# A change to a kernel

A Trainium2 kernel in raw Bass for eight cores. Each change is traced through the code before it is run; then its result is given, and at the end why.

## The inputs

From the reference program:

~~~python
kernel_name = 'mk_seq_preln_d1_jaxref_1024_0ae786'
def setup_inputs(seed: int = 0):
    np.random.seed(seed)
    _w = jnp.asarray
    def _L0_attn_setup():
        import jax, jax.numpy as jnp
        import numpy as np
        DIMS = 1024
        STATE = 2 * DIMS
        EPS = 1e-08
        def _rmsnorm(v, scale):
            d = v.shape[-1]
            n = jnp.sqrt(jnp.sum(v * v, axis=-1, keepdims=True)) * d ** (-0.5)
            return scale * v / (n + EPS)
        key = jax.random.key(seed)
        ks = jax.random.split(key, 5)
        x = jax.random.normal(ks[0], (4, 2048, DIMS), dtype=jnp.float32)
        ls_scale = jnp.ones((DIMS // 2,), dtype=jnp.float32)
        rs_scale = jnp.ones((DIMS // 2,), dtype=jnp.float32)
        split_scale = jnp.full((DIMS,), 0.1, dtype=jnp.float32)
        sk = (1.0 / DIMS) ** 0.5
        Wk = jax.random.uniform(ks[1], (DIMS, STATE), jnp.float32, -sk, sk)
        Wugg = jax.random.uniform(ks[2], (DIMS, 3 * STATE), jnp.float32, -sk, sk)
        so = (1.0 / STATE) ** 0.5
        Wout = jax.random.uniform(ks[3], (STATE, DIMS), jnp.float32, -so, so)
        return {'x': x, 'ls_scale': ls_scale, 'rs_scale': rs_scale, 'split_scale': split_scale, 'Wk': Wk, 'Wugg': Wugg, 'Wout': Wout}
    _L0_attn_in = _L0_attn_setup()
    def _L0_ffn_setup():
        import jax, jax.numpy as jnp
        import numpy as np
        D_MODEL, D_FF, N_EXPERTS, TOP_K = (1024, 4096, 4, 2)
        B, S = (4, 2048)
        key = jax.random.key(seed)
        ks = jax.random.split(key, 7)
        s_r = 1.0 / np.sqrt(D_MODEL)
        s_f = 1.0 / np.sqrt(D_FF)
        return {'x': jax.random.normal(ks[0], (B, S, D_MODEL), dtype=jnp.float32), 'Wr': jax.random.uniform(ks[1], (D_MODEL, N_EXPERTS), jnp.float32, -s_r, s_r), 'br': jnp.zeros((N_EXPERTS,), jnp.float32), 'W1': jax.random.uniform(ks[2], (N_EXPERTS, D_MODEL, D_FF), jnp.float32, -s_r, s_r), 'b1': jax.random.uniform(ks[3], (N_EXPERTS, D_FF), jnp.float32, -s_r, s_r), 'W2': jax.random.uniform(ks[4], (N_EXPERTS, D_FF, D_MODEL), jnp.float32, -s_f, s_f), 'b2': jax.random.uniform(ks[5], (N_EXPERTS, D_MODEL), jnp.float32, -s_f, s_f)}
    _L0_ffn_in = _L0_ffn_setup()
    _d = {
        "L0_attn_x": _L0_attn_in["x"],
        "L0_attn_ls_scale": _L0_attn_in["ls_scale"],
        "L0_attn_rs_scale": _L0_attn_in["rs_scale"],
        "L0_attn_split_scale": _L0_attn_in["split_scale"],
        "L0_attn_Wk": _L0_attn_in["Wk"],
        "L0_attn_Wugg": _L0_attn_in["Wugg"],
        "L0_attn_Wout": _L0_attn_in["Wout"],
        "L0_ffn_Wr": _L0_ffn_in["Wr"],
        "L0_ffn_br": _L0_ffn_in["br"],
        "L0_ffn_W1": _L0_ffn_in["W1"],
        "L0_ffn_b1": _L0_ffn_in["b1"],
        "L0_ffn_W2": _L0_ffn_in["W2"],
        "L0_ffn_b2": _L0_ffn_in["b2"],
    }
    _x0 = _d["L0_attn_x"]
    _d["L0_attn_x"] = jax.random.normal(jax.random.fold_in(jax.random.key(seed), 1), (8, 4096, 1024), dtype=_x0.dtype)
    del _x0
    return _d
~~~

## The kernel

This version passes the check below. Parts that the changes do not touch are left out, as marked.

~~~python
import contextlib
import numpy as np
import concourse.bass as bass
import concourse.mybir as mybir
from concourse.bass_utils import run_bass_kernel_spmd
F32 = mybir.dt.float32
BF16 = mybir.dt.bfloat16
I32 = mybir.dt.int32
AF = mybir.ActivationFunctionType
ALU = mybir.AluOpType
AX = mybir.AxisListType
D = 1024
S = 4096
# ... lines 14 to 16 left out
T = 512
MT = 4
KC = 8
NCH = S // T
NT = S // 128
JF = 32
# ... lines 23 to 25 left out
         + [(1, c, j) for c in range(NCH) for j in range(8, 16)])
UNIT = {u: i for i, u in enumerate(UNITS)}
# ... lines 28 to 39 stand in the diff
GOFF = [4 + 4 * NF + sum(GS[:k]) for k in range(NG)]
P0 = [{"E": 0, "F": 4 + 4 * k, "G": GOFF[min(k, NG - 1)]}[kind] for kind, k in ORDER]
NTL = 4 + 4 * NF + sum(GS)
TC = [sum(PT[:b]) for b in range(NP + 1)]
CAP = 6144
NSLOT = NE * CAP
PAD = S
R = 12
SLOT = (8, 9, 10, 11, 0, 1, 2, 3, 4, 5, 6, 7)
LN_EPS = 1e-5
# ... lines 50 to 60 stand in the diff
    def wait(self):
        if self.at is not None:
            self.eng.wait_ge(self.sem[self.at], self.n[self.at])
    def inc(self, instr, name):
        instr.then_inc(self.sem[name], 1)
        self.n[name] = self.n.get(name, 0) + 1
        self.at = name
def gate_value(i, w):
# ... lines 69 to 74 stand in the diff
    if i == 1:
        return [(1, 0), (1, 1)]
# ... lines 77 to 79 left out
        return [(i // 8 + 1, i % 8 - 1)]
    return []
# ... lines 82 to 90 stand in the diff
    return 6 + f % 2 if b == 0 else 4 * ((b + 1) % 2) + f
def build_program():
# ... lines 93 to 107 left out
    sW1 = nc.dram_tensor("sW1", [NE, 8, 128, KC, 512], BF16, kind="Internal").ap()
# ... lines 109 to 121 left out
    with contextlib.ExitStack() as stack:
        E = stack.enter_context
        idb = E(nc.sbuf_tensor("idb", [128, 128], BF16))
        tri = E(nc.sbuf_tensor("tri", [128, 128], BF16))
        ones = E(nc.sbuf_tensor("ones", [128, 128], BF16))
        sc_sb = E(nc.sbuf_tensor("sc_sb", [128, KC], F32))
# ... lines 128 to 148 left out
        aa = E(nc.sbuf_tensor("aa", [128, NT], F32))
        bb = E(nc.sbuf_tensor("bb", [128, NT], F32))
        bn2 = E(nc.sbuf_tensor("bn2", [128, 2, 2, 6], F32))
        mv2 = E(nc.sbuf_tensor("mv2", [128, NT, 2], F32))
        ve = E(nc.sbuf_tensor("ve", [128, NT], F32))
        r2 = E(nc.sbuf_tensor("r2", [128, NT], F32))
        nb2 = E(nc.sbuf_tensor("nb2", [128, NT], F32))
        lraw = E(nc.sbuf_tensor("lraw", [128, NT, 3], F32))
# ... lines 157 to 159 left out
        d2 = E(nc.sbuf_tensor("d2", [128, MT], F32))
# ... lines 161 to 164 left out
        rc = E(nc.sbuf_tensor("rc", [128, NE], F32))
        cmb = E(nc.sbuf_tensor("cmb", [128, 2, NE], BF16))
# ... lines 167 to 172 stand in the diff
        kmax = E(nc.sbuf_tensor("kmax", [128, 1], F32))
        oh = E(nc.sbuf_tensor("oh", [128, NE], F32))
# ... lines 175 to 196 left out
        xnT = phase_a.enter_context(nc.sbuf_tensor("xnT", [128, 2, KC, T], BF16))
# ... lines 198 to 213 left out
        lsrs = early.enter_context(nc.sbuf_tensor("lsrs", [128, 2, KC], F32))
# ... lines 215 to 228 left out
        pb = [E(nc.psum_tensor(f"pb{i}", [128, 512], F32)) for i in range(8)]
        pbb = [pb[i][:].bitcast(BF16) for i in range(8)]
        sem = {n: E(nc.semaphore(n)) for n in SEMS}
# ... lines 232 to 238 left out
        def wait_piece_used(eng, n):
            b, i = n // 16, n % 16
            if i < 8:
                eng.wait_ge(sem["p_1"], JF * b + 4 * i + 4)
            else:
# ... lines 244 to 246 left out
                else:
                    eng.wait_ge(sem["p_2"], 2 * TC[b] + (h + 1) * PT[b])
        def sync_program(sp):
            def load_x(c):
                b = c % 2
                if c >= 2:
                    sp.wait_ge(sem["v_x1"], c - 1)
# ... lines 254 to 260 stand in the diff
                sp.wait_ge(sem["p_a"], 4 * ((LAST0[c + 6] if c < 2 else UNIT[(1, c - 2, 15)]) + 1))
                if c < 2:
                    sp.wait_ge(sem[f"st_xn{c % 2}"], 64)
                sp.dma_start(out=xnT[:, c % 2].rearrange("p k t -> p (k t)"),
                             in_=sxn[c].rearrange("p k t -> p (k t)")).then_inc(sem[f"l_xn{c % 2}"], 16)
            def store_outs(c):
                sp.wait_ge(sem["v_o"], LAST0[c] + 1)
                sp.dma_start(out=souts[c].rearrange("p m j t -> p (m j t)"),
                             in_=ost[:, c % 2].rearrange("p m j t -> p (m j t)")).then_inc(sem[f"st_o{c % 2}"], 16)
            def load_xr(t):
                if t >= 4:
                    sp.wait_ge(sem["v_dot"], t - 3)
                    sp.wait_ge(sem["a_hi"], t - 3)
                    sp.wait_ge(sem[f"st_y{t % 4}"], 16 * (t // 4))
                sp.dma_start(out=xr[:, t % 4, :], in_=x_t[t]).then_inc(sem[f"l_xr{t % 4}"], 16)
            def load_om(t):
                c = t // MT
                if t >= 3:
                    sp.wait_ge(sem["p_o"], t - 2)
# ... lines 280 to 286 stand in the diff
            load_x(2)
            store_xnT(0)
            load_x(3)
            store_xnT(1)
            sp.wait_ge(sem["v_set"], 15)
# ... lines 292 to 297 left out
            for c in range(2, NCH):
# ... lines 299 to 302 left out
                if c == NCH - 1:
                    sp.wait_ge(sem["v_x1"], NCH)
                    sp.wait_ge(sem["p_t1"], 4 * NCH)
# ... lines 306 to 312 left out
            sp.wait_ge(sem["v_wrd"], 1)
# ... lines 314 to 318 left out
            def load_b1(b, e):
                sp.dma_start(out=b1c[:, b % 2, :], in_=b1s[:, e * JF:(e + 1) * JF]).then_inc(sem[f"l_b1{b % 2}"], 16)
# ... lines 321 to 323 left out
            def load_piece(b, i, e):
                n = 16 * b + i
                if n >= R:
                    wait_piece_used(sp, n - R)
                src = sW1[e, i] if i < 8 else sW2[e, i - 8]
                sp.dma_start(out=wa[:, SLOT[n % R], :], in_=src.rearrange("p k c -> p (k c)")
                             ).then_inc(sem[f"l_r{n % R}"], 16)
# ... lines 331 to 341 left out
            with sp.register("e0") as r:
                for c in range(1, NCH):
                    if c + 1 < NCH:
                        load_xnT(c + 1)
                    for m in range(MT):
# ... lines 347 to 349 left out
                        if c == NCH - 1 and m == 0:
                            sp.wait_ge(sem["v_s0"], 1)
# ... lines 352 to 363 left out
                sp.wait_ge(sem["p_o"], NT)
                sp.wait_ge(sem["v_dot"], NT)
                first_pieces(r, 8, 16)
            for b in range(1, NP):
                sp.wait_ge(sem["v_sch"], 1 if b == 1 else 2)
                if b >= 2:
                    sp.wait_ge(sem["a_ge"], JF * (b - 1))
                    sp.wait_ge(sem["v_b2"], TC[b - 1])
                with sp.register(f"e{b}") as r:
                    sp.reg_load(r, schi[0:1, PS[b]:PS[b] + 1])
                    for e in range(NE):
                        with sp.If_eq(r, e):
# ... lines 376 to 381 stand in the diff
            own = Own(gp, sem)
            row_end = gp.to_reg(S - 1)
            half_end = gp.to_reg(S // 2 - 1)
            slot_end = gp.to_reg(NSLOT - 1)
            def wstrip(w, lo, n):
                return wk_p[:, :, lo:lo + n] if w == 0 else wugg_p[:, :, {1: 1, 2: 0, 3: 2}[w], lo:lo + n]
            def load_strip(r, jq, w):
                gp.dma_start(out=wa[:, 4 * r + w, :].rearrange("p (k c) -> p k c", k=KC),
                             in_=wstrip(w, 512 * jq, 512)).then_inc(sem[f"l_w{r}{w}"], 16)
            def load_half(h, w):
                gp.dma_start(out=wa[:, w, :].rearrange("p (k c) -> p k c", k=KC)[:, :, 256 * h:256 * h + 256],
                             in_=wstrip(w, 256 * h, 256)).then_inc(sem[f"l_wh{w}" if h == 0 else f"l_w0{w}"], 16)
            def ln1_roots(c):
                gp.wait_ge(sem["v_s1"], c + 1)
                own.inc(gp.tensor_tensor(yy[:], vv[:], half[:, 0:12], ALU.pow), "g_s1")
                own.inc(gp.tensor_tensor(rr[:], vv[:, 8:12], half[:, 12:16], ALU.pow), "g_own")
                own.wait()
                q = slice(4 * c, 4 * c + 4)
                own.inc(gp.tensor_scalar(aa[:, q], rr[:], 1.0, None, ALU.add), "g_own")
                own.inc(gp.tensor_tensor(bb[:, q], nm[:, q], rr[:], ALU.mult), "g_ab")
                own.wait()
            def ln2_roots(t):
                gp.wait_ge(sem["v_var"], t + 1)
                own.inc(gp.tensor_scalar(ve[:, t:t + 1], mv2[:, t, 1:2], LN_EPS, None, ALU.add), "g_own")
# ... lines 406 to 408 left out
                own.inc(gp.tensor_scalar(nb2[:, t:t + 1], mv2[:, t, 0:1], r2[:, t:t + 1], -1.0, ALU.mult, ALU.mult),
                        "g_r2")
# ... lines 411 to 417 stand in the diff
                    gp.indirect_dma_start(
                        out=stab, out_offset=bass.IndirectOffsetOnAxis(ap=sidx[:, c, k, m:m + 1], axis=0),
                        in_=tabr[:, c, k, m, :], in_offset=None,
                        bounds_check=slot_end, oob_is_err=False).then_inc(sem["st_ta" if c < 4 else "st_tb"], 16)
            def gather_tab(b):
                for n in range(P0[b], P0[b] + PT[b]):
# ... lines 424 to 430 stand in the diff
                    gp.indirect_dma_start(
                        out=xg[b % 2][:, m, :], out_offset=None, in_=sxn2[0:S // 2] if b == 0 else sxn2,
                        in_offset=bass.IndirectOffsetOnAxis(ap=gidx[:, P0[b] + m:P0[b] + m + 1], axis=0),
                        bounds_check=half_end if b == 0 else row_end, oob_is_err=False).then_inc(sem[f"l_xg{b % 2}"], 16)
            def scatter_y(b):
                if b == 0:
                    for i in range(4):
# ... lines 438 to 443 stand in the diff
                        out=y_out, out_offset=bass.IndirectOffsetOnAxis(ap=tabc[:, P0[b] + m, 0:1], axis=0),
                        in_=acc[b % 2][:, m, :], in_offset=None,
                        bounds_check=row_end, oob_is_err=False, compute_op=ALU.add).then_inc(sem["st_sc"], 16)
            def iota(ap, pattern, channel):
                gp.iota(ap, pattern=pattern, base=0, channel_multiplier=channel,
                        allow_small_or_imprecise_dtypes=True).then_inc(sem["g_iota"], 1)
            iota(iii[:], [[-1, 128]], 1)
# ... lines 451 to 459 stand in the diff
            iota(bio[:], [[1, NF]], 0)
# ... lines 461 to 469 stand in the diff
            for c in range(NCH):
                for k in range(2):
                    gp.iota(tabr[:, c, k, :, 0], pattern=[[128, MT]], base=512 * c, channel_multiplier=1
                            ).then_inc(sem["g_iota"], 1)
            n_conv = 0
            for i in range(G1):
                if early_chunk(i) and i % 8 == 3:
                    ln1_roots(early_chunk(i))
                if 8 <= i < 12:
                    gp.wait_ge(sem["v_o"], i + 1)
                    load_strip(2, 2, i - 8)
                if i == LAST0[7] - 4:
# ... lines 482 to 488 stand in the diff
            gp.wait_ge(sem["p_a"], 4 * G1)
# ... lines 490 to 492 left out
            for c in range(NCH):
                for k in range(8):
# ... lines 495 to 501 left out
                    if c == 6 and k == 1:
                        gp.wait_ge(sem["v_s0"], 1)
                        gp.wait_ge(sem["st_ta"], 16 * 8 * 4)
                        gather_tab(0)
# ... lines 506 to 509 left out
                    if k in CASTS1[c]:
                        gp.wait_ge(sem["v_o"], i + 1)
# ... lines 512 to 514 left out
            for t in range(NT - 5, NT):
# ... lines 516 to 519 left out
            gp.wait_ge(sem["v_sch"], 1)
            gp.wait_ge(sem["st_tb"], 16 * 8 * 4)
            gather_tab(1)
            for i in range(2):
                gp.wait_ge(sem[f"st_h{i}"], 16 * NT // 2)
            gather_x(1)
            gp.wait_ge(sem["v_sch"], 2)
            gather_tab(2)
            gp.wait_ge(sem["p_o"], NT)
            for b in range(NP):
# ... lines 530 to 537 stand in the diff
                        n_conv += 1
                scatter_y(b)
            gp.wait_ge(sem["st_sc"], 16 * TC[NP])
        def vector_program(dv):
            own = Own(dv, sem)
            def op(instr, name="v_own", wait=True):
                own.inc(instr, name)
                if wait:
                    own.wait()
            dv.wait_ge(sem["g_iota"], 1)
            op(dv.tensor_single_scalar(idb[:], iii[:], 0.0, ALU.is_equal), "v_set", wait=False)
            op(dv.memset(carry[:, :, 0:1], 1.0), "v_set", wait=False)
            op(dv.memset(carry[:, :, 1:2], 0.0), "v_set", wait=False)
            def set_up():
                dv.wait_ge(sem["g_iota"], 7)
                op(dv.tensor_single_scalar(idf[:], iii[:], 0.0, ALU.is_equal), "v_set", wait=False)
                op(dv.tensor_single_scalar(tri[:], iii[:], 0.0, ALU.is_lt), "v_set", wait=False)
                op(dv.memset(ones[:], 1.0), "v_set", wait=False)
                op(dv.memset(cmb[:, 0, :], 0.0), "v_set", wait=False)
                op(dv.memset(lg[:, :, 0:1], 0.0), "v_set", wait=False)
                op(dv.memset(oh[:], 0.0), "v_set", wait=False)
                op(dv.tensor_single_scalar(cmpm[:, :, 0, :], edif[:, :, 0, :], 0.0, ALU.is_gt), "v_set", wait=False)
                op(dv.tensor_single_scalar(cmpm[:, :, 1, :], edif[:, :, 1, :], 0.0, ALU.is_lt), "v_set", wait=False)
                op(dv.memset(tini[:, :, 0:1], PAD), "v_set", wait=False)
                op(dv.memset(tini[:, :, 1:2], 0), "v_set", wait=False)
                dv.wait_ge(sem["l_br"], 16)
                op(dv.tensor_scalar(brd[:], brb[:, 1:4], brb[:, 0:1], None, ALU.subtract), "v_set")
            def ln1_stats(c, m):
                dv.wait_ge(sem[f"l_x{4 * (c % 2) + m}"], 16 * (c // 2 + 1))
# ... lines 567 to 581 left out
                op(dv.tensor_scalar(vv[:, 8:12], st4[:, 0, :], 0.5, LN_EPS, ALU.mult, ALU.add), "v_s1")
# ... lines 583 to 587 left out
            def ln1_apply(c, m):
                if c >= 2:
                    dv.wait_ge(sem["p_t1"], 4 * (c - 1))
                for h in range(2):
# ... lines 592 to 594 left out
                    op(dv.tensor_scalar(xn1[:, c % 2, m, h * 512:(h + 1) * 512],
                                        xl[:, c % 2, m, h * 512:(h + 1) * 512],
                                        nm[:, 4 * c + m:4 * c + m + 1], g8[:, m, h:h + 1],
                                        ALU.add, ALU.mult), name, wait=False)
            def scan(i):
# ... lines 600 to 603 left out
                dv.wait_ge(sem["a_g"], gate_value(i, 1))
                op(dv.tensor_mul(ut[:, b, :], bank[:, 0:512], ut[:, b, :]), "v_u")
# ... lines 606 to 610 left out
                dv.wait_ge(sem["a_g"], gate_value(i, 3))
# ... lines 612 to 618 left out
                op(dv.scalar_tensor_tensor(ost[:, c % 2, :, j % 8, :],
                                           kh[:, b, 1, 1:T + 1].rearrange("p (m t) -> p m t", m=MT),
                                           -1.0, gob[:, b, :].rearrange("p (m t) -> p m t", m=MT),
                                           ALU.mult, ALU.mult), "v_o", wait=False)
            def router_columns():
                dv.wait_ge(sem["l_wr"], 16)
                wr = xr[:].rearrange("p m d -> p (m d)").rearrange("p (d e) -> p d e", e=NE)
                for e in range(1, NE):
                    op(dv.tensor_sub(wrd[:, e - 1, :], wr[:, :, e], wr[:, :, 0]),
                       "v_wrd" if e == NE - 1 else "v_own", wait=False)
            def ln2_stats(t):
                m, (b0, b1) = t % 4, out_banks(t)
                dv.wait_ge(sem["a_base"], t + 1)
                dv.wait_ge(sem["p_o"], t + 1)
                op(dv.tensor_add(xr[:, m, 0:512], xr[:, m, 0:512], pb[b0][:, 0:512]), wait=False)
                op(dv.tensor_add(xr[:, m, 512:1024], xr[:, m, 512:1024], pb[b1][:, 0:512]), "v_add")
# ... lines 635 to 642 left out
            def route_masks(c):
# ... lines 644 to 663 left out
                op(dv.tensor_add(cmb[:, (c + 1) % 2, :], cmb[:, c % 2, :], rc[:]), "v_mk", wait=False)
                op(dv.reduce_sum(l2[:], sel[:, 0], axis=AX.X))
                if c >= 1:
                    dv.wait_ge(sem["a_w"], 2 * c)
                op(dv.tensor_sub(d2[:], l2[:], mx[:]), "v_d2")
# ... lines 669 to 686 left out
            def schedule_full():
                op(dv.scalar_tensor_tensor(nrem[:], oh[:], -512.0, cnt[:, 1, :], ALU.mult, ALU.add))
                op(dv.scalar_tensor_tensor(st_e[:], oh[:], 512.0, eoff[:, 0, :], ALU.mult, ALU.add), wait=False)
# ... lines 690 to 707 left out
            def schedule_ends():
# ... lines 709 to 712 left out
                op(dv.scalar_tensor_tensor(nrem[:], tk[:], -512.0, nrem[:], ALU.mult, ALU.add), wait=False)
                op(dv.scalar_tensor_tensor(st_e[:], tk[:], 512.0, st_e[:], ALU.mult, ALU.add))
                op(dv.tensor_tensor(ktg[:], nrem[:].unsqueeze(2).broadcast_to([128, NE, 12]), kt1[:], ALU.is_gt))
                op(dv.reduce_sum(kk[:], ktg[:], axis=AX.X))
                op(dv.scalar_tensor_tensor(kk[:], kk[:], 4.0, eio[:], ALU.mult, ALU.add))
                for s, n in enumerate(GS):
# ... lines 719 to 721 left out
                    op(dv.scalar_tensor_tensor(ejk[:], ohg[:], 1.0, eio[:], ALU.mult, ALU.mult,
                                               accum_out=esl[:, 1 + f:2 + f]))
                    op(dv.scalar_tensor_tensor(ejk[:], ohg[:], 1.0, st_e[:], ALU.mult, ALU.mult,
                                               accum_out=sl[:, f:f + 1]))
                    op(dv.scalar_tensor_tensor(st_e[:], ohg[:], 128.0 * n, st_e[:], ALU.mult, ALU.add), wait=False)
                    op(dv.scalar_tensor_tensor(kk[:], ohg[:], -4.0 * n, kk[:], ALU.mult, ALU.add))
                    op(dv.tensor_max(kk[:], kk[:], eio[:]), wait=False)
# ... lines 729 to 737 stand in the diff
                kc = KC // t
                bank = pbb[t2_bank(b, f)]
                dv.wait_ge(sem["p_x"], TC[b] + f + 1)
                op(dv.tensor_copy(xT[:, kc * f:kc * f + kc, 0:128 * t],
                                  bank[:, 0:1024].rearrange("p (k t) -> p k t", k=kc)), "v_xT", wait=False)
            for c in range(2):
# ... lines 744 to 746 left out
                ln1_scale(c)
                for m in range(MT):
# ... lines 749 to 755 stand in the diff
                ec, k = early_chunk(i), i % 8
                if ec:
# ... lines 758 to 790 left out
            ln2_dots(NT - 5)
            route_masks(NCH - 2)
            for t in range(NT - 4, NT):
                ln2_stats(t)
                if t == NT - 1:
# ... lines 796 to 801 stand in the diff
            gather_index(1)
            for b in range(NP):
                t = PT[b]
# ... lines 805 to 807 left out
                if b == 0:
                    for i in range(4):
                        dv.wait_ge(sem[f"st_y{i}"], 16 * NT // 4)
                    dv.wait_ge(sem["a_hi"], NT)
                elif b == 1:
                    dv.wait_ge(sem["p_o"], NT)
                    for i in range(2):
                        dv.wait_ge(sem[f"st_h{i}"], 16 * NT // 2)
                else:
                    dv.wait_ge(sem["st_sc"], 16 * TC[b - 1])
                for m in range(t):
                    n = P0[b] + m
                    op(dv.tensor_scalar(ac_[:, m, :], b2b[:, b % 2, :], w[:, n, 1:2], None, ALU.mult),
                       "v_b2", wait=m == t - 1)
# ... lines 822 to 836 left out
        def scalar_program(ac):
            own = Own(ac, sem)
            def op(instr, name="a_own", wait=True):
                own.inc(instr, name)
                if wait:
                    own.wait()
            def evict_x1(c, f):
                ac.wait_ge(sem["p_t1"], 4 * c + f + 1)
                if c == 0:
                    ac.wait_ge(sem["v_set"], 4)
                elif c >= 2 and f == 0:
                    ac.wait_ge(sem["p_a"], 4 * (LAST0[c - 2] + 1))
                    ac.wait_ge(sem[f"st_xn{c % 2}"], 16 * (c // 2))
                for k in range(2):
                    kc = 2 * f + k
                    op(ac.activation(xnT[:, c % 2, kc, :], pbb[t1_bank(c, f)][:, k * 512:(k + 1) * 512],
                                     AF.Copy, scale=sc_sb[:, kc:kc + 1]), "a_f", wait=False)
            def gates(i):
                j, b = UNITS[i][2], i % 2
                if i >= 2:
                    ac.wait_ge(sem["v_o"], i - 1)
                else:
                    ac.wait_ge(sem["v_set"], 4)
                op(ac.copy(kh[:, b, 0, 0:1], carry[:, j, 0:1]), wait=False)
                for w in (0, 1, 3):
                    ac.wait_ge(sem["p_a"], 4 * i + w + 1)
                    dst = {0: kh[:, b, 0, 1:T + 1], 1: ut[:, b, :], 3: gob[:, b, :]}[w]
                    op(ac.activation(dst, pb[(4 * i + w) % 6][:, 0:512], AF.Sigmoid), "a_g", wait=False)
            def residual(t):
                ac.wait_ge(sem[f"l_xr{t % 4}"], 16 * (t // 4 + 1))
                op(ac.activation(xr[:, t % 4, :], xr[:, t % 4, :], AF.Identity,
                                 bias=bb[:, t:t + 1], scale=aa[:, t:t + 1]), "a_base", wait=False)
            def store_y(t):
                ac.wait_ge(sem["v_add"], t + 1)
                ac.dma_start(out=y_t[t], in_=xr[:, t % 4, :]).then_inc(sem[f"st_y{t % 4}"], 16)
            def normed(t):
                ac.wait_ge(sem["g_r2"], t + 1)
                if t >= 2:
                    ac.wait_ge(sem[f"st_h{t % 2}"], 16 * (t // 2))
                op(ac.activation(hi[:, t % 2, :], xr[:, t % 4, :], AF.Identity,
                                 bias=nb2[:, t:t + 1], scale=r2[:, t:t + 1]), "a_hi")
# ... lines 878 to 883 stand in the diff
            ac.dma_start(allow_slow_non_contiguous=True, out=lsrs[:, 0, 0:4],
                         in_=ls_in.rearrange("(a p) -> p a", p=128)).then_inc(sem["l_c"], 16)
            ac.dma_start(allow_slow_non_contiguous=True, out=lsrs[:, 0, 4:8],
# ... lines 887 to 893 stand in the diff
                for c, half in turned_after(i):
                    evict_x1(c, 2 * half)
                    evict_x1(c, 2 * half + 1)
                if i == 3:
                    ac.wait_ge(sem["p_b1"], 1)
                    op(ac.copy(b1s[:], pb[6][:, 0:128]), "a_b1", wait=False)
# ... lines 900 to 912 left out
            for t in range(NT - 4, NT - 1):
                residual(t)
            store_y(NT - 5)
            normed(NT - 5)
            residual(NT - 1)
            weights(NCH - 2)
            for t in range(NT - 4, NT - 1):
                store_y(t)
                normed(t)
            for b in range(NP):
                n = 128 * PT[b]
                ac.wait_ge(sem[f"l_b1{b % 2}"], 16 * (b // 2 + 1))
                for j in range(JF):
                    if b == 0 and j == 4:
# ... lines 927 to 933 stand in the diff
                                     bias=b1c[:, b % 2, j:j + 1]), "a_ge", wait=False)
        def tensor_program(pe):
# ... lines 936 to 942 stand in the diff
                        i = pe.transpose(pbb[t1_bank(c, f)][:, k * 512 + m * 128:k * 512 + (m + 1) * 128],
                                         xn1[:, c % 2, m, kc * 128:(kc + 1) * 128], idb[:])
                i.then_inc(sem["p_t1"], 1)
            def first_transposes():
                pe.wait_ge(sem["v_set"], 1)
                for m in range(MT):
                    if m < MT - 1:
                        pe.wait_ge(sem["v_xm"], m + 1)
                    else:
                        pe.wait_ge(sem["v_x1"], 1)
                    for f in range(4):
                        for k in range(2):
                            kc = 2 * f + k
                            i = pe.transpose(pbb[t1_bank(0, f)][:, k * 512 + m * 128:k * 512 + (m + 1) * 128],
                                             xn1[:, 0, m, kc * 128:(kc + 1) * 128], idb[:])
                        if m == MT - 1:
                            i.then_inc(sem["p_t1"], 1)
            def wait_bank(q):
# ... lines 961 to 963 left out
                if w == 2:
                    pe.wait_ge(sem["v_u"], i + 1)
                else:
                    pe.wait_ge(sem["a_g"], gate_value(i, w))
# ... lines 968 to 973 left out
                return None
# ... lines 975 to 982 stand in the diff
                    q = 4 * i + w
                    wait_bank(q)
                    if landed_weights(i):
                        name, n = landed_weights(i)
# ... lines 987 to 992 stand in the diff
            def out_projection(t):
                c, m = t // MT, t % MT
                b0, b1 = out_banks(t)
                if m == 0:
                    pe.wait_ge(sem["v_o"], UNIT[(1, c, 15)] + 1)
                if c < NCH - 1:
                    pe.wait_ge(sem[f"l_om{t % 3}"], 16 * (t // 3 + 1))
                elif m == 0:
# ... lines 1001 to 1007 stand in the diff
                    if m == 1 and c >= 1:
                        pe.wait_ge(sem["v_slot"], c)
                    if c == NCH - 2 and m >= 2:
                        pe.wait_ge(sem["v_xT"], 2 * (m - 1))
# ... lines 1012 to 1024 left out
            def positions(c):
                bank = pb[pos_bank(c)]
                pe.wait_ge(sem["v_mk"], c + 1)
                pe.wait_ge(sem["v_add"], 4 * c + 5 if c < NCH - 2 else NT - 1)
# ... lines 1029 to 1036 left out
            def transposes2(b, f):
                t = PT[b]
                kc = KC // t
                for k in range(kc):
                    for m in range(t):
                        col = 128 * (k * t + m)
                        i = pe.transpose(pbb[t2_bank(b, f)][:, col:col + 128],
                                         xg[b % 2][:, m, (kc * f + k) * 128:(kc * f + k + 1) * 128], idb[:])
                i.then_inc(sem["p_x"], 1)
            def landed_rows(b):
                pe.wait_ge(sem[f"l_xg{b % 2}"], 16 * sum(PT[k] for k in range(b + 1) if k % 2 == b % 2))
            def landed(n):
                pe.wait_ge(sem[f"l_r{n % R}"], 16 * (n // R + 1))
            first_transposes()
            for i in range(G1):
                projections(i)
                for c, half in turned_after(i):
                    transposes1(c, 2 * half)
                    transposes1(c, 2 * half + 1)
# ... lines 1056 to 1062 stand in the diff
            for c in range(NCH):
                for k in range(8):
# ... lines 1065 to 1069 left out
                    if c == NCH - 1 and k in (4, 6):
                        if k == 4:
                            landed_rows(0)
                        pe.wait_ge(sem["v_add"], 4 * (c - 1) + k // 2)
                        transposes2(0, k - 4)
                        transposes2(0, k - 3)
            for t in range(NT - 4, NT):
                out_projection(t)
            for b in range(NP):
                t = PT[b]
                n = 128 * t
                pe.wait_ge(sem["v_xT"], TC[b + 1])
                if b == 0:
                    pe.wait_ge(sem["v_add"], NT - 2)
                else:
                    pe.wait_ge(sem["v_ev"], 2 * TC[b - 1] + PT[b - 1])
# ... lines 1086 to 1093 stand in the diff
                        i = pe.matmul(pb[p1_bank(b, j)][:, 0:n], lhsT=wa[:, sl_, col:col + 128],
                                      rhs=xT[:, kc, 0:n], start=(kc == 0), stop=(kc == KC - 1))
                    i.then_inc(sem["p_1"], 1)
                    if b == 0 and j == 3:
                        positions(NCH - 2)
# ... lines 1099 to 1105 stand in the diff
                for h in range(2):
                    to = p2_bank(b, h)
                    for g in range(4):
                        piece = 16 * b + 8 + 4 * h + g
                        landed(piece)
                        sl_ = SLOT[piece % R]
                        if h == 0 and g == 2 and b + 1 < NP:
                            pe.wait_ge(sem["a_ge"], JF * (b + 1))
                            landed_rows(b + 1)
                            for f in range(PT[b + 1]):
                                transposes2(b + 1, f)
                        if h == 1 and g == 0:
                            pe.wait_ge(sem["a_ge"], JF * (b + 1))
                            if b + 1 < NP:
                                pe.wait_ge(sem["v_xT"], TC[b + 1] + min(t, PT[b + 1]))
                        for jj in range(8):
                            j = 8 * g + jj
                            if h == 0 and j >= 28:
                                pe.wait_ge(sem["a_ge"], JF * b + j + 1)
# ... lines 1125 to 1167 left out
~~~

## The check

Each version is built for the chip and then run in the instruction-level simulator with its race detector on. The run must end, and the outputs must be finite and agree with the reference within bounds. A version can fail by a data race, a semaphore race, a deadlock, NaN or inf, wrong values, a read of memory that it has not written, or a refusal by the build. The simulator fills memory that was never written with NaN and refuses most reads of bytes that still belong to an earlier tile.

## Change 1, to the kernel above

~~~diff
--- before.py
+++ after.py
@@ -28,12 +28,12 @@
 LAST0 = {c: UNIT[(0, c, 7)] for c in range(NCH)}
 G1 = 64
 REGION = (0, 1, 2, 0)
-CASTS1 = ((), (1, 3, 5, 7), (1, 3, 5, 7), (1, 3, 5, 7), (1, 3, 5, 7), (1, 3, 5, 7), (1, 3, 5), ())
+CASTS1 = ((),) + ((0, 1, 3, 5, 7),) * 5 + ((1, 3, 5), ())
 NF = 12
 GS = (4, 2, 2, 2, 2, 1, 1, 1)
 NG = len(GS)
 ORDER = [("E", 0), ("F", 0), ("F", 1), ("F", 2), ("F", 3), ("F", 4), ("G", 1), ("F", 5), ("G", 5), ("F", 6), ("G", 2),
-         ("F", 7), ("G", 6), ("F", 8), ("G", 3), ("F", 9), ("G", 7), ("F", 10), ("G", 4), ("G", 0), ("F", 11)]
+         ("F", 7), ("G", 6), ("F", 8), ("G", 3), ("F", 9), ("G", 4), ("F", 10), ("G", 0), ("F", 11), ("G", 7)]
 NP = len(ORDER)
 PT = [GS[k] if kind == "G" else 4 for kind, k in ORDER]
 PS = [{"E": 0, "F": 1 + k, "G": 1 + NF + k}[kind] for kind, k in ORDER]
@@ -50,11 +50,11 @@
 RMS_EPS = 1e-8
 SEMS = ("l_c l_br l_b1v l_wh0 l_wh1 l_wh2 l_wh3 l_w00 l_w01 l_w02 l_w03 l_w10 l_w11 l_w12 l_w13 l_w20 l_w21 l_w22 l_w23 "
         "l_wo l_wr l_tini st_xn0 st_xn1 l_xn0 l_xn1 st_o0 st_o1 l_om0 l_om1 l_om2 l_omt l_xr0 l_xr1 l_xr2 l_xr3 "
-        "st_y0 st_y1 st_y2 st_y3 st_h0 st_h1 cv0 cv1 cv2 cv3 st_ta st_tb l_id0 l_id1 l_b10 l_b11 l_b20 l_b21 "
+        "st_y0 st_y1 st_y2 st_y3 st_h0 st_h1 cv0 cv1 cv2 cv3 st_ta st_tb l_b10 l_b11 l_b20 l_b21 "
         "l_xg0 l_xg1 st_sc g_iota g_own g_s1 g_ab g_r2 p_a p_t1 p_o p_pos p_b1 p_x p_1 p_2 p_2p "
-        "a_own a_g a_f a_base a_hi a_w a_b1 a_ge "
-        "v_own v_set v_u v_o v_s1 v_xm v_x1 v_add v_var v_dot v_mk v_d2 v_slot v_tab v_s0 v_sch v_gi v_xT v_b2 v_ev v_wrd"
-        ).split() + [f"l_x{i}" for i in range(8)] + [f"l_r{i}" for i in range(R)]
+        "a_own a_g a_f a_th a_base a_hi a_w a_b1 a_ge "
+        "v_own v_set v_u v_o v_s1 v_xm v_f0 v_w7 v_x1 v_add v_var v_dot v_mk v_d2 v_slot v_tab v_s0 v_sch v_gi v_xT v_b2 v_ev v_wrd"
+        ).split() + [f"l_x{i}" for i in range(8)] + [f"l_r{i}" for i in range(R)] + [f"l_id{b}" for b in range(NP)]
 class Own:
     def __init__(self, eng, sem):
         self.eng, self.sem, self.n, self.at = eng, sem, {}, None
@@ -69,6 +69,8 @@
     return 3 * i + {0: 1, 1: 2, 3: 3}[w]
 def out_banks(t):
     return (2 * (t - 28), 2 * (t - 28) + 1) if 28 <= t < 31 else (6, 7)
+def turned(c):
+    return 8 * c + 4
 def early_chunk(i):
     return 2 + i // 8 if i < 48 else None
 def turned_after(i):
@@ -82,9 +84,11 @@
 def pos_bank(c):
     return 6 if c < NCH - 2 else 4 + c - (NCH - 2)
 def t1_bank(c, f):
-    return f if c == 0 else 6 + f % 2
+    return (6, 7, 4, 5)[f] if c == 0 else 6 + f % 2
 def p1_bank(b, j):
-    return 4 * (b % 2) + j % 4
+    return (0, 1, 2, 3, 6, 7)[j % 6] if b == 0 else 4 * (b % 2) + j % 4
+def p1_depth(b):
+    return 6 if b == 0 else 4
 def p2_bank(b, h):
     return 4 * ((b + 1 + h) % 2)
 def t2_bank(b, f):
@@ -167,6 +171,8 @@
         slot = E(nc.sbuf_tensor("slot", [128, MT, NE], F32))
         sel = E(nc.sbuf_tensor("sel", [128, 2, MT, NE], F32))
         tabr = E(nc.sbuf_tensor("tabr", [128, NCH, 2, MT, 2], I32))
+        th = E(nc.sbuf_tensor("th", [128, MT], F32))
+        dum = E(nc.sbuf_tensor("dum", [128, 1], F32))
         sidx = E(nc.sbuf_tensor("sidx", [128, NCH, 2, MT], I32))
         cnt = E(nc.sbuf_tensor("cnt", [128, 2, NE], F32))
         kk = E(nc.sbuf_tensor("kk", [128, NE], F32))
@@ -254,7 +260,9 @@
                 for m in range(MT):
                     sp.dma_start(out=xl[:, b, m, :], in_=x_t[4 * c + m]).then_inc(sem[f"l_x{4 * b + m}"], 16)
             def store_xnT(c):
-                sp.wait_ge(sem["a_f"], 8 * (c + 1))
+                sp.wait_ge(sem["a_f"], turned(c))
+                if c == 0:
+                    sp.wait_ge(sem["v_f0"], 4)
                 sp.dma_start(out=sxn[c].rearrange("p k t -> p (k t)"),
                              in_=xnT[:, c % 2].rearrange("p k t -> p (k t)")).then_inc(sem[f"st_xn{c % 2}"], 16)
             def load_xnT(c):
@@ -280,7 +288,7 @@
                 sp.wait_ge(sem[f"st_o{c % 2}"], 16 * (c // 2 + 1))
                 sp.dma_start(out=om[:, t % 3], in_=souts[c][:, t % MT]).then_inc(sem[f"l_om{t % 3}"], 16)
             load_x(0)
-            sp.wait_ge(sem["l_x3"], 16)
+            sp.wait_ge(sem["l_wh3"], 16)
             load_x(1)
             sp.dma_start(out=b1v[:], in_=b1_in.rearrange("e (x y) -> (e x) y", y=128)).then_inc(sem["l_b1v"], 16)
             sp.dma_start(out=brb[:], in_=br_in[None, :].broadcast_to([128, NE])).then_inc(sem["l_br"], 16)
@@ -376,6 +384,8 @@
                             sp.wait_ge(sem[f"cv{e}"], 256)
                             load_b1(b, e)
                             load_b2(b, e)
+                            if b == 1:
+                                sp.wait_ge(sem["l_xg1"], 16 * PT[1])
                             for i in range(16):
                                 load_piece(b, i, e)
         def gpsimd_program(gp):
@@ -411,7 +421,10 @@
             def scatter_table(c, k):
                 if k == 0:
                     gp.wait_ge(sem["v_tab"], c + 1)
-                    gp.wait_ge(sem["a_w"], 2 * c + 2)
+                    if c < NCH - 1:
+                        gp.wait_ge(sem["a_w"], 2 * c + 2)
+                    else:
+                        gp.wait_ge(sem["v_w7"], 2)
                     if c == 0:
                         gp.wait_ge(sem["l_tini"], 16)
                 for m in range(MT):
@@ -424,7 +437,7 @@
                     gp.indirect_dma_start(
                         out=tabc[:, n, :], out_offset=None, in_=stab,
                         in_offset=bass.IndirectOffsetOnAxis(ap=tix[:, n:n + 1], axis=0),
-                        bounds_check=slot_end, oob_is_err=False).then_inc(sem[f"l_id{b % 2}"], 16)
+                        bounds_check=slot_end, oob_is_err=False).then_inc(sem[f"l_id{b}"], 16)
             def gather_x(b):
                 gp.wait_ge(sem["v_gi"], b + 1)
                 for m in range(PT[b]):
@@ -438,6 +451,8 @@
                         gp.wait_ge(sem[f"st_y{i}"], 16 * NT // 4)
                 else:
                     gp.wait_ge(sem["st_sc"], 16 * TC[b])
+                if b + 1 < NP and PT[b + 1] < MT:
+                    gp.wait_ge(sem["p_1"], JF * (b + 2))
                 for m in range(PT[b]):
                     gp.wait_ge(sem["v_ev"], 2 * TC[b] + PT[b] + m + 1)
                     gp.indirect_dma_start(
@@ -451,9 +466,8 @@
             own.inc(gp.memset(half[:, 0:12], 0.5), "g_own")
             own.inc(gp.memset(half[:, 12:16], -0.5), "g_own")
             own.wait()
-            for h in range(2):
-                for w in range(4):
-                    load_half(h, w)
+            for w in range(4):
+                load_half(0, w)
             iota(eio[:], [[1, NE]], 0)
             iota(kio[:], [[1, 2]], 0)
             iota(pm[:], [[128, MT]], 1)
@@ -461,9 +475,12 @@
             iota(eoff[:], [[0, MT], [CAP, NE]], 0)
             iota(edif[:], [[-1, NE], [0, 2], [1, NE]], 0)
             ln1_roots(0)
+            gp.wait_ge(sem["l_x7"], 16)
+            for w in range(4):
+                load_half(1, w)
+            ln1_roots(1)
             for w in range(4):
                 load_strip(1, 1, w)
-            ln1_roots(1)
             gp.iota(kt[:], pattern=[[0, NE], [T, 8]], base=T, channel_multiplier=0,
                     allow_small_or_imprecise_dtypes=True).then_inc(sem["g_iota"], 1)
             iota(kt1[:], [[0, NE], [128, 12]], 0)
@@ -482,7 +499,7 @@
                     gp.wait_ge(sem["p_a"], 4 * (i + 1))
                     for w in range(4):
                         load_strip(0, 3, w)
-                if 16 <= i < 56 and i % 8 in (1, 2, 4, 5, 6):
+                if 16 <= i < 48 and i % 8 in (1, 2, 4, 5, 6):
                     gp.wait_ge(sem["v_o"], i + 1)
                     conv(gp, n_conv)
                     n_conv += 1
@@ -530,8 +547,8 @@
                 if b + 2 < NP:
                     gp.wait_ge(sem["p_x"], TC[b + 1])
                     gather_x(b + 2)
-                if b + 3 < NP:
-                    gather_tab(b + 3)
+                for k in {0: (3,), 1: (4, 5), 2: (6, 7, 8, 9), 3: (10, 11, 12, 13, 14), 4: (15, 16, 17, 18, 19, 20)}.get(b, ()):
+                    gather_tab(k)
                 if 1 <= b < 5:
                     for _ in range(4):
                         conv(gp, n_conv)
@@ -729,9 +746,8 @@
                     op(dv.tensor_scalar(tix[:, GOFF[s]:GOFF[s] + n], pm[:, 0:n], sl[:, f:f + 1], None, ALU.add))
                 op(dv.tensor_copy(schi[:, 1 + NF:1 + NF + NG], esl[:, 1 + NF:1 + NF + NG]), "v_sch")
             def gather_index(b):
-                n = sum(PT[k] for k in range(b + 1) if k % 2 == b % 2)
                 q = slice(P0[b], P0[b] + PT[b])
-                dv.wait_ge(sem[f"l_id{b % 2}"], 16 * n)
+                dv.wait_ge(sem[f"l_id{b}"], 16 * PT[b])
                 op(dv.tensor_single_scalar(gidx[:, q], tabc[:, q, 0], float(S - 1), ALU.min), "v_gi", wait=False)
             def evict_x(b, f):
                 t = PT[b]
@@ -749,7 +765,11 @@
                     ln1_apply(c, m)
                 if c == 0:
                     dv.wait_ge(sem["l_c"], 48)
-                    op(dv.tensor_mul(sc_sb[:], lsrs[:, 0, :], lsrs[:, 1, :]), "v_set", wait=False)
+                    op(dv.tensor_mul(sc_sb[:], lsrs[:, 0, :], lsrs[:, 1, :]), "v_set")
+                    for kc in range(4, KC):
+                        dv.wait_ge(sem["p_t1"], kc // 2 + 1)
+                        op(dv.tensor_scalar(xnT[:, 0, kc, :], pbb[t1_bank(0, kc // 2)][:, (kc % 2) * 512:(kc % 2 + 1) * 512],
+                                            sc_sb[:, kc:kc + 1], None, ALU.mult), "v_f0", wait=False)
             set_up()
             for i in range(G1):
                 scan(i)
@@ -796,6 +816,10 @@
                     route_rows(NCH - 2)
                 ln2_dots(t)
             route_masks(NCH - 1)
+            dv.wait_ge(sem["a_th"], 1)
+            for k in range(2):
+                op(dv.tensor_scalar(tabr[:, NCH - 1, k].bitcast(F32)[:, :, 1], th[:], -0.5 if k == 0 else 0.5, 0.5,
+                                    ALU.mult, ALU.add), "v_w7", wait=False)
             route_rows(NCH - 1)
             schedule_full()
             schedule_ends()
@@ -878,6 +902,9 @@
                 ac.dma_start(out=xn2_t[t], in_=hi[:, t % 2, :]).then_inc(sem[f"st_h{t % 2}"], 16)
             def weights(c):
                 ac.wait_ge(sem["v_d2"], c + 1)
+                if c == NCH - 1:
+                    op(ac.activation(th[:], d2[:], AF.Tanh, scale=0.5), "a_th", wait=False)
+                    return
                 for k in range(2):
                     op(ac.activation(tabr[:, c, k].bitcast(F32)[:, :, 1], d2[:], AF.Sigmoid,
                                      scale=-1.0 if k == 0 else 1.0), "a_w", wait=False)
@@ -887,7 +914,9 @@
                          in_=rs_in.rearrange("(a p) -> p a", p=128)).then_inc(sem["l_c"], 16)
             ac.dma_start(allow_slow_non_contiguous=True, out=lsrs[:, 1, :],
                          in_=sp_in.rearrange("(a p) -> p a", p=128)).then_inc(sem["l_c"], 16)
-            for f in range(4):
+            ac.wait_ge(sem["v_set"], 1)
+            op(ac.activation(dum[:], idb[:, 0:1], AF.Sigmoid), wait=False)
+            for f in range(2):
                 evict_x1(0, f)
             for i in range(G1):
                 gates(i)
@@ -927,7 +956,7 @@
                         store_y(NT - 1)
                     if b == 0 and j == 6:
                         normed(NT - 1)
-                    if b == 0 and j == 11:
+                    if b == 0 and j == 10:
                         weights(NCH - 1)
                     ac.wait_ge(sem["p_1"], JF * b + j + 1)
                     op(ac.activation(h1[:, j, 0:n], pb[p1_bank(b, j)][:, 0:n], AF.Gelu,
@@ -936,7 +965,7 @@
             def transposes1(c, f):
                 n = 4 * c + f
                 pe.wait_ge(sem["v_x1"], c + 1)
-                pe.wait_ge(sem["a_f"], 2 * (n - 1))
+                pe.wait_ge(sem["a_f"], 2 * (n - 1) - 4)
                 for k in range(2):
                     kc = 2 * f + k
                     for m in range(MT):
@@ -975,8 +1004,8 @@
             def projections(i):
                 g, c, j = UNITS[i]
                 r = REGION[j // 4]
-                if g == 0:
-                    pe.wait_ge(sem["a_f"], 8 * (c + 1))
+                if g == 0 and i > 0:
+                    pe.wait_ge(sem["a_f"], turned(c))
                 elif j == 8:
                     pe.wait_ge(sem[f"l_xn{c % 2}"], 16 * (c // 2 + 1))
                 for w in range(4):
@@ -987,6 +1016,11 @@
                         pe.wait_ge(sem[f"{name}{w}"], n)
                     for kc in range(KC):
                         col = kc * 512 + (j % 4) * 128
+                        if q == 0:
+                            if kc < 4:
+                                pe.wait_ge(sem["a_f"], kc + 1)
+                            else:
+                                pe.wait_ge(sem["v_f0"], kc - 3)
                         p = pe.matmul(pb[q % 6][:, 0:512], lhsT=wa[:, 4 * r + w, col:col + 128],
                                       rhs=xnT[:, c % 2, kc, :], start=(kc == 0), stop=(kc == KC - 1))
                     p.then_inc(sem["p_a"], 1)
@@ -1001,7 +1035,7 @@
                     pe.wait_ge(sem["l_omt"], 64)
                 if t == 0:
                     pe.wait_ge(sem["l_wo"], 64)
-                    pe.wait_ge(sem["a_f"], 8 * NCH)
+                    pe.wait_ge(sem["a_f"], turned(NCH - 1))
                 if t < 28 or t == NT - 1:
                     if t >= 1:
                         pe.wait_ge(sem["v_add"], min(t, 28))
@@ -1056,7 +1090,7 @@
                 if i == 3:
                     pe.wait_ge(sem["l_b1v"], 16)
                     pe.wait_ge(sem["v_set"], 15)
-                    pe.wait_ge(sem["a_f"], 16)
+                    pe.wait_ge(sem["a_f"], turned(1))
                     pe.transpose(pb[6][:, 0:128], b1v[:], idf[:]).then_inc(sem["p_b1"], 1)
                 if i == 11:
                     pe.wait_ge(sem["a_b1"], 1)
@@ -1086,8 +1120,10 @@
                 for j in range(JF):
                     if j % 4 == 0:
                         landed(16 * b + j // 4)
-                    if j >= 4:
-                        pe.wait_ge(sem["a_ge"], JF * b + j - 3)
+                    if j >= p1_depth(b):
+                        pe.wait_ge(sem["a_ge"], JF * b + j - p1_depth(b) + 1)
+                    if b == 0 and j == 4:
+                        pe.wait_ge(sem["v_add"], NT)
                     sl_ = SLOT[(16 * b + j // 4) % R]
                     for kc in range(KC):
                         col = kc * 512 + (j % 4) * 128
@@ -1099,7 +1135,7 @@
                     if b == 0 and j == 12:
                         positions(NCH - 1)
                 if b == 0:
-                    pe.wait_ge(sem["v_add"], NT)
+                    pe.wait_ge(sem["a_ge"], 30)
                     pe.wait_ge(sem["v_slot"], NCH)
                 else:
                     pe.wait_ge(sem["v_ev"], 2 * TC[b])
~~~

### Trace

1. The hunks, in order.
 - CASTS1 adds k=0 for c=1..5. ORDER moves G4, G0, F11 and G7.
 - SEMS: l_id per pass; new a_th, v_f0, v_w7.
 - turned(c)=8c+4. t1_bank(0,f) becomes 6,7,4,5. p1_bank for b=0 uses six banks 0-3,6,7.
 - New tiles th, dum.
 - store_xnT, load_x(1) gate, an l_xg1 wait before b=1 pieces.
 - scatter_table waits v_w7 for c=7; gather_tab uses l_id{b}; scatter_y gains a p_1 wait.
 - Half and strip loads reordered; conv range cut to i<48; gather_tab batched.
 - Vector evicts kc 4..7 of chunk 0; Scalar evicts f 0,1.
 - Tanh replaces Sigmoid for chunk 7.
 - Tensor waits follow: turned, per-kc waits at q=0, v_add NT at j==4, a_ge 30.

2. Conversion counts. Old phase A: i in 16..55 with i%8 in five residues, 5 groups × 5 = 25. New: 16..47, 4×5 = 20, so five fewer. CASTS1 old: 5×4+3 = 23; new: 5×5+3 = 28, so five more. The total is conserved, and cv thresholds of 256 stand. CASTS1 for k=0 waits `v_o >= i+1`, with i on a left-out line, as for the other k.

3. ORDER and PT. Passes: E0, F0, F1, F2, F3, F4, G1, F5, G5, F6, G2, F7, G6, F8, G3, F9, G4, F10, G0, F11, G7. That is 21 entries, with G0..G7 and F0..F11 each once. PT: 4×6, 2, 4, 1, 4, 2, 4, 1, 4, 2, 4, 2, 4, 4, 4, 1; G4 has size 2. P0 and PS follow by kind. Does any left-out line fix the last pass? PT[20]=1 where it was 4; transposes2 with t=1 gives kc=8, f=0, columns to 1024, which is legal, as G5 already does it.

4. Chunk 0 eviction counts. evict_x1(0,f) for f=0,1 emits 4 a_f. Each later chunk emits 8, so after chunk c a_f = 8c+4 = turned(c). transposes1: `2 * (n - 1) - 4`, with n=4c+f. At n=4 (c=1,f=0): 2, banks 6. Evict of chunk 0 f=0 (bank 6) finishes at a_f=2. At n=5: 4, bank 7, finished at a_f=4. At n=6: 6, which is chunk 1 f=0 done. This matches two-deep reuse of banks 6 and 7.

5. Banks 4 and 5 of chunk 0 are read by Vector (v_f0). Which matmul writes bank 4 next? q=4 is i=1, w=0. Before it, q=0 waited v_f0 up to 4 at kc=7 on Tensor, so both reads are complete. Banks 0-3 were untouched by transposes. q=0 writes bank 0, so nothing overlaps in bank use while Vector reads 4 and 5.

6. Vector eviction: sc_sb product is now waited by own.wait on "v_set". Order of v_set: idb, carry, carry, sc = 4; Scalar waits v_set>=4 in evict_x1(0). own.at after waits: unchanged counts to 15. xnT write first use of buffer 0. p_t1 at f=2 requires kc//2+1 = 3; kc=4,5 -> 3, kc=6,7 -> 4. first_transposes increments p_t1 once per f at m=3, so 3 means f=2 is complete. The chunk 0 v_x1 comes from Vector itself earlier, so no cycle. Vector's c=1 stats follow after it: Tensor does not need them. Bank geometry: pbb has 1024 bf16, (kc%2)*512 fits.

7. Who else reads chunk 0's xnT? store_xnT(0) waits a_f 4 and v_f0 4. projections(i>0) waits a_f only, yet Tensor itself already waited v_f0 at q=0. evict_x1(2, ·) waits p_a and st_xn. All four Vector writes precede.

8. Scalar start: `ac.wait_ge(sem["v_set"], 1)` then `dum` from idb: idb is the first v_set op. v_set>=1 is met by idb only, since Vector runs in order: are increments of idb and carry memset ordered? The same engine's FIFO completes them in order, and first_transposes makes the same wait. dum is written once and never read.

9. Loads. load_half(1,w) now follows `l_x7 >= 16`. Pool waits on SP's load_x(1), which waits l_wh3>=16, raised by load_half(0,3), issued on Pool before. No cycle. ln1_roots(0) before it needs v_s1 1, from x0 loads. l_x7 later receives chunk 3's increment, after load_x(3) waits v_x1>=2. Chunk 1's ln1_apply needs ln1_roots(1)'s g_s1, on Pool after this wait, so v_x1=2 cannot come before Pool passes. Ordered. iota counts: the order of iotas is untouched, only DMA moved; set_up waits g_iota 7, after the Vector c loop, which needs roots(1). The seven include iotas before.

10. l_w0 halves: columns 256..511 needed by j=2; the names l_w0{w} remain, as landed_weights expects.

11. Sigmoid by tanh: sigmoid(d)=0.5+0.5·tanh(d/2); k=0 uses scale -1.0, giving 0.5-0.5·tanh. Multiplier -0.5 for k=0 matches. tabr column 1 as F32 written by Vector; Pool waits v_w7 2 before the c=7 scatters. Was a_w for c=7 used elsewhere? route_masks(c) waits a_w 2c: at c=7, 14, from chunks 0..6. Fine. d2 of chunk 7 is read by th only; a_th waited before the dv op. Is th visible? yes by a_th.

12. Deadlock test of a_th. Vector waits a_th right after route_masks(7), which emits v_d2. Scalar reaches weights(7) at b=0, j==10, before waiting p_1 11. It needs p_1 up to 10 from Tensor (j=0..9). Tensor at j=4 waits v_add NT: ln2_stats(31) on Vector, before route_masks(7). j=6.. wait a_ge j-5. ln2_stats(31) needs a_base 32 and p_o 32, both earlier. route_masks(7) needs ln2_dots(31) which needs normal roots, and perhaps a_hi of normed(31) at Scalar j==6, before p_1 7. Tensor reaches j=6 needing a_ge 1. positions(6) at j==3 waits v_add NT-1 and v_mk 7, and its bank is 4. No loop.

13. p1_bank for b=0 uses banks 6,7 at j=4,5. Their prior users: out_banks(31)=(6,7), read by ln2_stats(31); `v_add >= NT` at j==4 closes that. Banks 4,5 hold positions(6), positions(7) and out_banks(30). Banks 0-3 at j=0..3: out_banks(28,29), read by v_add NT-2=30. transposes2(0,f): t2_bank(0,f)=6+f%2, drained by v_xT TC[1] at pass start. positions for c=6 is in bank 4: v_add 31 covers t=30 reads.

14. Second matmul of b=0: p2_bank(0,0)=4, p2_bank(0,1)=0. At h=0 banks 4..7 are written while gelu reads of banks 6,7 may be pending. With j%6 in {4,5}: j=28 and 29 are the last in banks 6,7; a_ge>=30 covers j=29. Banks 4,5 hold positions 6 and 7: v_slot NCH closes. j=30,31 map to banks 0,1.
 
15. transposes2(1,f) at h=0, g==2: t2_bank(1,f)=4*((2)%2)+f = 0+f. It waits a_ge 32. Closed. Pass b=1: p1 banks 4..7, depth 4; its waits v_ev stand. At j<4, banks 4..7 hold p2 h=0, read under `v_ev >= 2*TC[0]+PT[0]` = 4. Fine.

16. gather_tab batching. After b=0: 3; b=1: 4,5; 2: 6-9; 3: 10-14; 4: 15-20; with 0,1,2 earlier: all 21 once. gather_index(b) timing is on left-out lines; each waits l_id{b} 16·PT[b]. gather_x(b+2) at Pool iteration b waits v_gi b+3. For b=1: v_gi 4 needs l_id3, issued at b=0. b=2 needs 4, issued at b=1. b=4 needs 6, issued at 2. Each precedes. tix for passes ≥3 needs v_sch 2, already waited.

17. scatter_y's new wait: if PT[b+1]<4, p_1 >= 32(b+2), that is pass b+1's first matmul complete. Does pass b+1's first matmul need scatter b? It needs xT of b+1 (gather_x(b+1), issued earlier) and v_ev of pass b-1 and b. Vector at pass b+1 biases waits st_sc TC[b], scatter b-1. v_ev for pass b does not need scatter b. SP pieces for b+1 wait v_b2 TC[b-1+...], a_ge and cv. cv256: conv done by Pool in b 1..4, before scatter_y; PT[b+1]<4 first at b=5, after. gather_x(b+2) precedes scatter_y(b) and only needs p_x. For b=19, PT[20]=1: p_1 21·32=672, reached. Vector's v_b2 for b+1 waits st_sc TC[b], not b+1. Load pieces of b+1 at SP wait v_b2 TC[b]; pass b-1's bias. No cycle.

18. SP's new l_xg1 wait: 16·PT[1]=64, by gather_x(1), issued on Pool before pass loop; gather needs v_gi 2, whose gather_index(1) is on Vector after schedule. Could l_xg1 receive pass 3's increment before this wait? gather_x(3) waits p_x TC[2]=8, after pass 1's transposes landed. These come on Tensor at pass 0's h=0 g=2, which does not need pass 1 pieces: R=12, pass 0 pieces are 0..15, all loaded by first_pieces. So SP could still sit at l_xg1 when gather_x(3) issues? The wait ge 64 is met exactly after 4 DMAs landed; landed_rows(1) on Tensor waits the same 64 before p_x. SP's wait may therefore be still pending as new increments arrive, though the value is already ≥64, so no later increment can decide it.
 Nothing orders SP's l_xg1 wait before gather_x(3). So SP can execute the l_xg1 wait at 64 or at 128. Does that make a semaphore race? The ≥ wait is already met in both, since pass 3's increments come only after p_x 8, behind landed_rows(1)'s own wait for 64.

19. The cv dependency: Pool at b=1 waits p_x TC[2]=8 for gather_x(3), from Tensor in pass 0; conv at b=1 follows. Which experts those casts serve is on left-out lines, with the total unchanged by step 2.

20. Final weighing. The remaining exposure is the Vector route_rows(7) after the a_th wait and Tensor's positions(7) at j==12, which waits v_mk 8, emitted before a_th. Tensor reaches it under a_ge 7. The riskiest new access is gelu bank reuse 6/7 at the end of pass 0's first product, closed by `pe.wait_ge(sem["a_ge"], 30)`. No step follows to a failure; a clean run is forecast, with unseen lines around evict and gather_index leaving some doubt.

Verdict before the run: it passes the check (chance of passing: 77 in 100).

### Result

The version passed the check. It also gave the right result on a Trainium2 chip.

## Why change 1 passed

A near version failed with a data race:

~~~text
PsumBankConflict: PSUM bank conflict (core 0): PE WRITE(pb0) and the earlier Activation READ(pb0) both use PSUM bank 0, partitions 0-31, and nothing orders them: the earlier instruction is Activation instruction #6 and engine PE is only synchronized with Activation instructions through #5.
Prior Instruction I-8015 : ACT Activation out=[dt.bfloat16@xnT_set+512:[[8192, 128], [1, 512]]] in=[dt.bfloat16@pb0_set+512:[[1024, 128], [1, 512]], 0, dt.float32@sc_sb_set+1:[[8, 128], [1, 1]], 0] func=ActivationFunctionType.Copy  update:S[a_f]++1
[cut]
~~~

From that version to this one:

~~~diff
--- before.py
+++ after.py
@@ -85,5 +85,5 @@
     return 6 if c < NCH - 2 else 4 + c - (NCH - 2)
 def t1_bank(c, f):
-    return f if c == 0 else 6 + f % 2
+    return (6, 7, 4, 5)[f] if c == 0 else 6 + f % 2
 def p1_bank(b, j):
     return (0, 1, 2, 3, 6, 7)[j % 6] if b == 0 else 4 * (b % 2) + j % 4
@@ -769,5 +769,5 @@
                     for kc in range(4, KC):
                         dv.wait_ge(sem["p_t1"], kc // 2 + 1)
-                        op(dv.tensor_scalar(xnT[:, 0, kc, :], pbb[kc // 2][:, (kc % 2) * 512:(kc % 2 + 1) * 512],
+                        op(dv.tensor_scalar(xnT[:, 0, kc, :], pbb[t1_bank(0, kc // 2)][:, (kc % 2) * 512:(kc % 2 + 1) * 512],
                                             sc_sb[:, kc:kc + 1], None, ALU.mult), "v_f0", wait=False)
             set_up()
~~~

The risky place is the first projection. Once `if g == 0 and i > 0:` removes its whole-chunk wait, the q=0 matmuls, writing `pb[q % 6]` = pb0, start at kc=0 after `pe.wait_ge(sem["a_f"], kc + 1)`, that is a_f >= 1. Scalar's second copy of chunk 0 may still be running then.

`return (6, 7, 4, 5)[f] if c == 0` keeps it right: chunk 0 is evicted by Scalar from pb6 and pb7 and by Vector from pb4 and pb5, so no eviction of chunk 0 reads pb0. After the chunk 0 transposes, Tensor next writes pb4 at q=4, after q=0 has waited v_f0 up to 4. transposes1(1,0) and (1,1) rewrite pb6 and pb7 after a_f 2 and 4.

The near version had `return f if c == 0`, which put f=0 in pb0. Its message names the pair: a PE write of pb0 against the Activation read `pb0_set+512` with `sc_sb_set+1`, the kc=1 copy (#6), while PE was synchronized only through #5. The earlier kernel also used bank f, but `pe.wait_ge(sem["a_f"], 8 * (c + 1))` held the first matmul for all eight copies.

The rule, from the message and the Trainium skill's PSUM page, is that two engines on one bank and quadrant must be ordered, whatever the addresses. The passing version also ran right on the chip; no chip run of the near one is shown.

The trace in hindsight. Step 5 decided it: "Banks 0-3 were untouched by transposes. q=0 writes bank 0". Step 20 nevertheless ranked the reuse of banks 6 and 7 as riskiest; a_ge >= 30 does cover j=28 and 29 there. Step 6 is false in "Tensor does not need them": transposes1(1, f) waits v_x1 >= 2, which Vector's chunk 1 work raises. Its no-cycle finding stands, since p_t1 3 and 4 come from first_transposes. Step 17 is false in "only needs p_x": gather_x(b+2) also waits v_gi b+3, as step 16 says. Step 9 (who waits g_s1), step 10 (landed_weights), step 16 (when gather_index runs) and step 18 (what first_pieces loads) rested on left-out lines. Step 12 guessed at a_hi. The pass settles the doubts of steps 12, 17 and 18 over a cycle or a semaphore race for the simulated run.

To carry over. When one whole-chunk wait before a matmul is split into waits per slice, list which engines may still be reading the PSUM bank that the matmul writes, since the first slice's wait covers only the first eviction.
